# A change to a kernel

A Trainium2 kernel in Tile. Each change is traced through the code before it is run; then its result is given, and at the end why.

## The reference

~~~python
import numpy as np
import jax
import jax.numpy as jnp
def _softmax(x, axis=-1):
    return jax.nn.softmax(x, axis=axis)
def _gelu(x):
    return jax.nn.gelu(x, approximate=True)
def _silu(x):
    return jax.nn.silu(x)
def _sigmoid(x):
    return jax.nn.sigmoid(x)
def _layernorm(x, axis=-1, eps=1e-05):
    m = jnp.mean(x, axis=axis, keepdims=True)
    v = jnp.var(x, axis=axis, keepdims=True)
    return (x - m) / jnp.sqrt(v + eps)
def _scatter_add(tgt, idx, src, axis=0):
    return tgt.at[idx].add(src)
def _segment_sum(src, seg, n):
    return jax.ops.segment_sum(src, seg, n)
kernel_name = 'mk_gnn_resnorm_d1_gnn_r8_f15b8b'
def setup_inputs(seed: int=0):
    np.random.seed(seed)
    _w = jnp.asarray
    def _rec_inputs():
        import jax
        import jax.numpy as jnp
        _gk = jax.random.key(seed)
        x = -0.0002117 + 1 * jax.random.normal(jax.random.fold_in(_gk, 1), (6250, 256), jnp.float32)
        src = jax.random.randint(jax.random.fold_in(_gk, 2), (100000,), 0, 6250, jnp.int32)
        dst = jnp.minimum((6250 * jax.random.uniform(jax.random.fold_in(_gk, 3), (100000,)) ** 2.0).astype(jnp.int32), 49999)
        _o = jnp.argsort(dst, stable=True)
        src = src[_o]
        dst = dst[_o]
        return (x, src, dst)
    x, src, dst = _rec_inputs()
    def _L0_gnn_setup():
        import jax, jax.numpy as jnp
        import numpy as np
        N_NODES = 12500
        N_EDGES = 200000
        NFEAT, NHID, NCLASS = (256, 512, 256)
        def _init_params(key):
            ks = jax.random.split(key, 8)
            s = 0.02
            p = {'W1a': jax.random.normal(ks[0], (NFEAT, NHID), jnp.float32) * s, 'b1a': jnp.zeros((NHID,), jnp.float32), 'W1b': jax.random.normal(ks[1], (NHID, NHID), jnp.float32) * s, 'b1b': jnp.zeros((NHID,), jnp.float32), 'W2a': jax.random.normal(ks[2], (NHID, NHID), jnp.float32) * s, 'b2a': jnp.zeros((NHID,), jnp.float32), 'W2b': jax.random.normal(ks[3], (NHID, NCLASS), jnp.float32) * s, 'b2b': jnp.zeros((NCLASS,), jnp.float32), 'eps1': jnp.zeros((), jnp.float32), 'eps2': jnp.zeros((), jnp.float32)}
            return p
        def _gin_agg(h, src, dst, eps, n_nodes):
            agg = jax.ops.segment_sum(h[src], dst, num_segments=n_nodes)
            return (1.0 + eps) * h + agg
        key = jax.random.key(seed)
        kx, ke, kp = jax.random.split(key, 3)
        x = jax.random.normal(kx, (N_NODES, NFEAT), jnp.float32)
        edge_index = jax.random.randint(ke, (2, N_EDGES), 0, N_NODES, jnp.int64)
        inp = {'x': x, 'edge_index': edge_index}
        inp.update(_init_params(kp))
        return inp
    _L0_gnn_all = _L0_gnn_setup()
    _L0_gnn_in = {k: v for k, v in _L0_gnn_all.items() if k in ('W1a', 'b1a', 'W1b', 'b1b', 'W2a', 'b2a', 'W2b', 'b2b', 'eps1', 'eps2')}
    del _L0_gnn_all
    return {'x': x, 'src': src, 'dst': dst, 'L0_gnn_W1a': _L0_gnn_in['W1a'], 'L0_gnn_b1a': _L0_gnn_in['b1a'], 'L0_gnn_W1b': _L0_gnn_in['W1b'], 'L0_gnn_b1b': _L0_gnn_in['b1b'], 'L0_gnn_W2a': _L0_gnn_in['W2a'], 'L0_gnn_b2a': _L0_gnn_in['b2a'], 'L0_gnn_W2b': _L0_gnn_in['W2b'], 'L0_gnn_b2b': _L0_gnn_in['b2b'], 'L0_gnn_eps1': _L0_gnn_in['eps1'], 'L0_gnn_eps2': _L0_gnn_in['eps2']}
def reference(x, src, dst, L0_gnn_W1a, L0_gnn_b1a, L0_gnn_W1b, L0_gnn_b1b, L0_gnn_W2a, L0_gnn_b2a, L0_gnn_W2b, L0_gnn_b2b, L0_gnn_eps1, L0_gnn_eps2):
    import jax
    import jax.numpy as jnp
    def _L0_gnn_ref(x, edge_index, W1a, b1a, W1b, b1b, W2a, b2a, W2b, b2b, eps1, eps2):
        import jax, jax.numpy as jnp
        import numpy as np
        N_NODES = 12500
        N_EDGES = 200000
        NFEAT, NHID, NCLASS = (256, 512, 256)
        def _init_params(key):
            ks = jax.random.split(key, 8)
            s = 0.02
            p = {'W1a': jax.random.normal(ks[0], (NFEAT, NHID), jnp.float32) * s, 'b1a': jnp.zeros((NHID,), jnp.float32), 'W1b': jax.random.normal(ks[1], (NHID, NHID), jnp.float32) * s, 'b1b': jnp.zeros((NHID,), jnp.float32), 'W2a': jax.random.normal(ks[2], (NHID, NHID), jnp.float32) * s, 'b2a': jnp.zeros((NHID,), jnp.float32), 'W2b': jax.random.normal(ks[3], (NHID, NCLASS), jnp.float32) * s, 'b2b': jnp.zeros((NCLASS,), jnp.float32), 'eps1': jnp.zeros((), jnp.float32), 'eps2': jnp.zeros((), jnp.float32)}
            return p
        def _gin_agg(h, src, dst, eps, n_nodes):
            agg = jax.ops.segment_sum(h[src], dst, num_segments=n_nodes)
            return (1.0 + eps) * h + agg
        src, dst = (edge_index[0], edge_index[1])
        n = x.shape[0]
        h = _gin_agg(x, src, dst, eps1, n)
        h = jax.nn.relu(h @ W1a + b1a)
        h = jax.nn.relu(h @ W1b + b1b)
        h = _gin_agg(h, src, dst, eps2, n)
        h = jax.nn.relu(h @ W2a + b2a)
        out = h @ W2b + b2b
        return out
    edge_index = jnp.stack([src, dst])
    x = _layernorm(x + _L0_gnn_ref(x, edge_index, L0_gnn_W1a, L0_gnn_b1a, L0_gnn_W1b, L0_gnn_b1b, L0_gnn_W2a, L0_gnn_b2a, L0_gnn_W2b, L0_gnn_b2b, L0_gnn_eps1, L0_gnn_eps2), axis=-1)
    return x
~~~

## The kernel

This version passes the check below. Parts that the changes do not touch are left out, as marked.

~~~python
import math
from contextlib import ExitStack
import concourse.bass as bass
import concourse.tile as tile
from concourse import mybir
from concourse.masks import make_identity
from concourse._compat import with_exitstack
F32 = mybir.dt.float32
I32 = mybir.dt.int32
F16 = mybir.dt.float16
BF16 = mybir.dt.bfloat16
AF = mybir.ActivationFunctionType
ALU = mybir.AluOpType
AX = mybir.AxisListType
P = 128
EPS_LN = 1e-5
GRP = 20
PARTS = 4
SLOTS = 32
BURST = 4
PIECES = 6
HEAVY = (6, 5)
# ... lines 23 to 29 stand in the diff
ACCS = 8
LAG = 7
BLOCKS = 2
BANKS = 8
BANK = 512
SPREAD = 5.0
TILES = 2
# ... lines 37 to 45 left out
def span(N, E, e, n, sigmas, extra=0):
    per = E * E / (2.0 * N * e)
    root = (sigmas + math.sqrt(sigmas * sigmas + 4 * n)) / 2
    return root * root / per + 1 + extra
def counted(N, E, tiles):
    def node(e):
        return N * min((e + deviation(e, E)) / E, 1.0) ** 2
    total = 0
    while (
        node((total + PARTS) * P) < tiles * P
        and span(N, E, (total + PARTS) * P, P, SIGMAS) <= W
    ):
        total += PARTS
    taken, at = [], 0
    for n in (8, 4, 2, 1):
        a = at
        while at + n <= total and span(N, E, (at + n) * P, n * P, SIGMAS) <= W:
            at += n
        if at > a:
            taken.append((a, at, n))
    return total, taken
def steps(N, E, taken, tiles):
    def reached(c):
        return N * min((c * P + deviation(c * P, E)) / E, 1.0) ** 2
    todo = sorted(((c, n) for a, b, n in taken for c in range(a, b, n)), reverse=True)
    return todo, [
        max(i for i, (c, n) in enumerate(todo) if reached(c + n) >= t * P) for t in range(tiles)
    ]
def lowest_from(N, E, nodes, chunks):
    c = 0
    while c < chunks and N * max((c * P - deviation(c * P, E)) / E, 0.0) ** 2 < nodes:
        c += 1
    return c
def places(N, E, c, chunks):
    def node(e, side):
        return N * min(max((e + side * deviation(e, E)) / E, 0.0), 1.0) ** 2
# ... lines 82 to 94 left out
def spread(groups, N, E, work, dense):
# ... lines 96 to 100 left out
    low, high = 0.0, max(per) + work / sum(chunks)
    for _ in range(60):
        level = (low + high) / 2
        if sum(n * max(level - p, 0.0) for n, p in zip(chunks, per)) < work:
            low = level
# ... lines 106 to 126 left out
):
    nc = tc.nc
    N, D = x.shape
    E = src.shape[0]
    H = w1a.shape[1]
    KD, KH = D // P, H // P
    NT = -(-N // P)
    NCH = -(-E // P)
    NC, taken = counted(N, E, HEAVY[0])
    STEPS, END = steps(N, E, taken, HEAVY[0])
# ... lines 137 to 140 left out
    NG = len(groups)
# ... lines 142 to 153 left out
    const = ctx.enter_context(tc.tile_pool(name="const", bufs=1))
    dram = ctx.enter_context(tc.tile_pool(name="dram", bufs=1, space=bass.MemoryType.DRAM))
    h1 = dram.tile([N, H], F32, name="h1")
# ... lines 157 to 176 left out
    numbers = const.tile([P, NT * W], mybir.dt.float16, name="numbers")
    nc.gpsimd.iota(numbers, pattern=[[1, NT * W]], base=0, channel_multiplier=0,
                   allow_small_or_imprecise_dtypes=True)
    members = {}
    for g, (c0, h) in enumerate(groups):
# ... lines 182 to 189 left out
        for number in (1, 2)
# ... lines 191 to 210 left out
    def together(first, others):
        for o in others:
            tc.add_manual_dep(first.ins, o.ins.name, SYNC, reason="together")
# ... lines 214 to 218 left out
    with tc.tile_pool(name="prep", bufs=2) as prep, tc.tile_pool(
        name="prepp", bufs=2, space=bass.MemoryType.PSUM
    ) as prepp:
        first = prep.tile([P, P], F32, tag="first", name="first", bufs=1)
# ... lines 223 to 249 left out
        def load(a, to, c0):
            m = min(P, NCH - c0)
            raw = prep.tile([P, P], I32, tag="raw", name="raw", bufs=8)
            if c0 + m > full:
                nc.vector.memset(raw, 0)
                m1 = full - c0
                if m1:
                    nc.sync.dma_start(
                        raw[:m1], a[c0 * P : full * P].rearrange("(c e) -> c e", e=P)
                    )
                nc.sync.dma_start(
                    raw[m1 : m1 + 1, :rest], a[full * P :].rearrange("(c e) -> c e", c=1)
                )
            else:
                nc.sync.dma_start(
                    raw[:m], a[c0 * P : (c0 + m) * P].rearrange("(c e) -> c e", e=P)
                )
            rawf = prep.tile([P, P], F32, tag="rawf", name="rawf", bufs=4)
            nc.vector.tensor_copy(rawf[:m], raw[:m])
            tp = prepp.tile([P, P], F32, tag="tp", name="tp")
            nc.tensor.transpose(tp[:, :m], rawf[:m, :], ident[:m, :m])
            nc.vector.tensor_copy(to[:, c0 : c0 + m], tp[:, :m])
        at_first = sorted({c // P * P for i in range(PIECES) for c, _ in pieces[1][i][1]})
        for c0 in at_first:
# ... lines 274 to 276 left out
        for c0 in range(0, NCH, P):
            load(dst, dsti, c0)
        for c0 in range(0, NCH, P):
# ... lines 280 to 295 left out
        for g0, g1 in runs:
# ... lines 297 to 301 left out
            for j in range(PARTS):
                at = slice(j * SLOTS, (j + 1) * SLOTS)
# ... lines 304 to 326 left out
        wb = prep.tile([P, NG], I32, tag="wb", name="wb", bufs=1)
        nc.vector.tensor_scalar(wb, basei, P - 1, None, op0=ALU.bitwise_and)
        own = prep.tile([P, NG], F32, tag="own", name="own", bufs=1)
        nc.vector.scalar_tensor_tensor(own, wb, part, tb, op0=ALU.is_gt, op1=ALU.add)
# ... lines 331 to 356 left out
        room = prep.tile([P, 2, NG], F32, tag="room", name="room", bufs=1)
        nc.vector.tensor_tensor(room[:, 0, :], tb, lowest, op=ALU.subtract)
        nc.vector.tensor_tensor(room[:, 1, :], highest, most, op=ALU.subtract)
        nc.vector.tensor_reduce(worst[:, 2:4], room, axis=AX.X, op=ALU.min)
# ... lines 361 to 363 left out
        cp = prepp.tile([P, NC], F32, tag="cp", name="cp", bufs=1)
        nc.tensor.matmul(cp, first, dstf[:, :NC], start=True, stop=True)
        for a, b, n in taken:
            nc.vector.tensor_tensor(
                near[:, a:b].rearrange("p (s c) -> p s c", c=n),
                dstf[:, a:b].rearrange("p (s c) -> p s c", c=n),
                cp[:, a:b].rearrange("p (s c) -> p s c", c=n)[:, :, 0:1].to_broadcast(
# ... lines 371 to 375 left out
        nc.vector.tensor_scalar(start, start, RING * P - 1, None, op0=ALU.bitwise_and)
        nc.vector.tensor_reduce(worst[:, 4:5], near, axis=AX.X, op=ALU.max)
        nc.vector.tensor_reduce(worst[:, 5:6], near, axis=AX.X, op=ALU.min)
        nc.vector.tensor_scalar(bad[:, 4:5], worst[:, 4:5], float(W - 1), None, op0=ALU.is_gt)
        nc.vector.tensor_scalar(bad[:, 5:6], worst[:, 5:6], 0.0, None, op0=ALU.is_lt)
        ends = [STEPS[e][0] for e in END] + [NC]
        assert HEAVY[0] == HEAVY[1] or ends[HEAVY[1]] >= NC2
        for t in range(HEAVY[0]):
# ... lines 384 to 390 left out
        if NC > EXACT:
            apart = prep.tile([P, NC - EXACT], F32, tag="apart", name="apart", bufs=1)
            nc.vector.tensor_tensor(apart, dstf[:, EXACT:NC], dstf[:, : NC - EXACT], op=ALU.subtract)
            j = slice(7 + HEAVY[0], 8 + HEAVY[0])
            nc.vector.tensor_reduce(worst[:, j], apart, axis=AX.X, op=ALU.min)
            nc.vector.tensor_scalar(bad[:, j], worst[:, j], 1.0, None, op0=ALU.is_lt)
        if HEAVY[0] > RING:
            j = slice(8 + HEAVY[0], 9 + HEAVY[0])
            nc.vector.tensor_reduce(worst[:, j], dstf[:, LOW:NC], axis=AX.X, op=ALU.min)
            nc.vector.tensor_scalar(
                bad[:, j], worst[:, j], float((HEAVY[0] - RING) * P), None, op0=ALU.is_lt
            )
        fp = prepp.tile([1, 9 + HEAVY[0]], F32, tag="fp", name="fp", bufs=1)
        nc.tensor.matmul(fp, ones, bad, start=True, stop=True)
        fsum = prep.tile([1, 1], F32, tag="fsum", name="fsum", bufs=1)
        nc.vector.tensor_reduce(fsum, fp, axis=AX.X, op=ALU.add)
        nc.vector.tensor_copy(flag, fsum)
    e1 = const.tile([P, 2], F32, name="e1")
# ... lines 409 to 424 stand in the diff
        nc.scalar.dma_start(b1a_s, b1a.rearrange("(k p) -> p k", p=P))
        nc.scalar.dma_start(b2a_s, b2a.rearrange("(k p) -> p k", p=P))
    b1b_s = const.tile([P, H], F32, name="b1b_s")
    nc.scalar.dma_start(b1b_s, b1b.partition_broadcast(P))
    lneps = const.tile([P, 1], F32, name="lneps")
    nc.vector.memset(lneps, EPS_LN)
    def rows(t):
        return min(P, N - t * P)
    def thirds(to, of):
        nc.scalar.copy(to[0], of)
        nc.vector.tensor_tensor(of, of, to[0], op=ALU.subtract)
        nc.scalar.copy(to[1], of)
        nc.vector.tensor_tensor(to[2], of, to[1], op=ALU.subtract)
    def norm(pool, y, m, r):
# ... lines 439 to 446 left out
        o = pool.tile([P, D], F32, tag="o", name="o", bufs=3)
# ... lines 448 to 451 left out
    def ordered(ctx):
        odram = ctx.enter_context(
            tc.tile_pool(name="odram", bufs=1, space=bass.MemoryType.DRAM)
        )
        ctx.enter_context(tc.manual_schedule())
        ranges = [range(k, min(k + RANGE, NT)) for k in range(0, NT, RANGE)]
        kept = [
            odram.tile([len(ranges), P, RANGE, n * P], F16, name=f"kept{i}")
# ... lines 460 to 466 stand in the diff
                return range(lo[g] if number == 1 else max(lo[g], tiles), hi[g] + 1)
            first_use, last_use = {}, {}
            for k, g in enumerate(order):
                for t in reach(g):
                    first_use.setdefault(t, k)
                    last_use[t] = k
            heavy = list(range(tiles))
            ts = [t for t in range(tiles, NT) if last_use[t] < len(order) - 1]
            tail = [t for t in range(tiles, NT) if last_use[t] == len(order) - 1]
            blocks = [l[i : i + TILES] for l in (heavy, ts, tail) for i in range(0, len(l), TILES)]
            kk = width // P
            edge = ctx.enter_context(tc.tile_pool(name=f"edge{number}", bufs=3))
            dense = ctx.enter_context(tc.tile_pool(name=f"dense{number}", bufs=2))
            psum = ctx.enter_context(
                tc.tile_pool(name=f"psum{number}", bufs=1, space=bass.MemoryType.PSUM)
# ... lines 482 to 489 left out
            if number == 2:
                late = edge.tile([P, PIECES * BURST * D], F32, name="late", bufs=1)
                places.append(late)
            sels = {}
            once = number == 1
            left = {
                t: (0 if t >= tiles else 1 if once else len(ranges)) for t in range(NT)
            }
            turned = {}
            uses = {t: 0 for t in range(NT)}
            for g in order:
                for t in reach(g):
                    uses[t] += 1
            def whole(ts):
                return sum(rows(t) == P for t in ts)
            def seed(ts):
                while len(held) >= ACCS:
                    if not blockwise.todo:
                        due(all=True)
                    assert blockwise.todo
# ... lines 510 to 512 left out
                a = edge.tile([P, TILES, width], F32, tag="acc", name="acc", bufs=ACCS)
                n = whole(ts)
                if n:
                    nc.sync.dma_start(
                        a[:, :n, :],
                        table[ts[0] * P : (ts[0] + n) * P, :].rearrange("(k p) d -> p k d", p=P),
# ... lines 519 to 527 left out
            def select(g):
                if g in sels:
                    return
                c0, h = groups[g]
# ... lines 532 to 603 left out
            def block(ts):
# ... lines 605 to 617 left out
                zt = dense.tile([P, kk, TILES * P], F32, tag="zt", name="zt")
                for i, t in enumerate(ts):
                    m = rows(t)
                    pt = place(kk * P, whole=True)
                    a = acc.pop(t)
                    for k in range(kk):
# ... lines 624 to 626 left out
                    def turn(ap, t=t, i=i, m=m):
                        to = zt[:, :, i * P : i * P + m]
                        ap = ap.rearrange("p (k j) -> p k j", j=P)[:, :, :m]
                        if t in turned:
                            nc.vector.tensor_tensor(to, ap, turned[t][:, :, :m], op=ALU.add)
# ... lines 632 to 636 left out
                    yield 0.11 * kk
                while pending:
                    yield None
                ht = dense.tile([P, KH, TILES * P], F32, tag="ht", name="ht")
                for f in range(KH):
                    ph = place(TILES * P, whole=True)
                    for k in range(kk):
                        nc.tensor.matmul(
                            ph[0][:, :nb], wa[:, k, f * P : (f + 1) * P], zt[:, k, :nb],
                            start=(k == 0), stop=(k == kk - 1),
                        )
                    result(ph, lambda ap, f=f: nc.scalar.activation(
                        ht[:, f, :nb], ap[:, :nb], AF.Relu, bias=ba[:, f : f + 1]
                    ))
                    yield 0.00167 * kk * nb
                while pending:
                    yield None
                for i, t in enumerate(ts):
                    m = rows(t)
                    po = place(wide, whole=True)
                    for f in range(KH):
                        nc.tensor.matmul(
                            po[0][:m], ht[:, f, i * P : i * P + m], wb[:, f, :],
                            start=(f == 0), stop=(f == KH - 1),
                        )
                    result(po, lambda ap, t=t, m=m, i=i: finish(dense, t, m, ap, i, early))
                    yield 0.00167 * KH * wide
# ... lines 664 to 675 stand in the diff
                            xr[:, :n, :],
                            table[ks[0] * P : (ks[0] + n) * P, :].rearrange("(k p) d -> p k d", p=P),
                        )
                    if n < len(ks):
                        nc.sync.dma_start(xr[: rows(ks[n]), n, :], table[ks[n] * P : N, :])
                    units.append((ks, n, xr))
                return units
            def pieces_of(units):
# ... lines 684 to 690 stand in the diff
                        b = min(a + at_once, n)
                        thirds([xp[:, i, a:b, :] for i in range(3)], xr[:, a:b, :])
                    if n < len(ks):
                        m = rows(ks[n])
                        thirds([xp[:m, i, n, :] for i in range(3)], xr[:m, n, :])
                    for j, k in enumerate(ks):
# ... lines 697 to 730 stand in the diff
                        nc.vector.tensor_tensor(acc[t], ap, acc[t], op=ALU.add)
                        left[t] -= 1
# ... lines 733 to 744 stand in the diff
                        ci = dense.tile([P, RANGE, m], F16, tag="ci", name="ci", bufs=3)
                        nc.sync.dma_start(ci[:, : len(ks), :], kept[1][r, :, : len(ks), :])
# ... lines 747 to 753 stand in the diff
                ready(0)
                sums = [place(n) for _ in range(kk)]
                if high:
                    more = place(kk * m, whole=True)
                for r, ks in enumerate(ranges):
                    bring(r + 2)
                    if r + 1 < len(ranges):
                        loaded[r + 1] = load(r + 1)
                    nc.sync.dma_start(
                        kept[0][r, :, : len(ks), :], at[:, ks[0] : ks[0] + len(ks), :n]
                    )
                    for j, k in enumerate(ks):
                        if j == len(ks) // 2:
# ... lines 767 to 773 stand in the diff
                                )
                                if high:
                                    nc.tensor.matmul(
                                        more[0][:, f * m : (f + 1) * m], x_,
                                        aside_[r][: rows(k), j, :],
                                        start=(k == 0 and h == 0 and f == 0),
                                        stop=(k == NT - 1 and h == 2 and f == kk - 1),
                                        skip_group_check=True,
                                    )
                        yield COLUMN * 3 * kk * (n + m)
                result = edge.tile([P, kk, n + m], F32, name="turned", bufs=1)
                todo = kk + bool(high)
                def kept_all():
                    nonlocal todo
                    todo -= 1
                    if not todo:
                        for i, t in enumerate(heavy):
                            turned[t] = result[:, :, i * P : (i + 1) * P]
                            left[t] -= 1
                for f in range(kk):
                    def keep(ap, f=f):
                        nc.scalar.copy(result[:, f, :n], ap)
                        kept_all()
                    complete(sums[f])
                    take_later(sums[f], keep)
                if high:
                    def keep_more(ap):
                        nc.scalar.copy(result[:, :, n:], ap.rearrange("p (f c) -> p f c", c=m))
                        kept_all()
# ... lines 803 to 813 stand in the diff
                spot = edge.tile([P, NC], F32, tag="spot", name="spot", bufs=1)
                nc.vector.tensor_copy(spot, si)
                nc.vector.scalar_tensor_tensor(
                    spot, spot, float(W), near, op0=ALU.mult, op1=ALU.add
                )
# ... lines 819 to 833 stand in the diff
                        ready.append((a, b, made))
                def add(c, cs):
                    nonlocal added
                    v = nc.values_load(
                        start[0:1, c : c + 1], engines=[mybir.EngineType.DVE],
                        min_val=0, max_val=RING * P - 1,
                        skip_runtime_bounds_check_because="it is taken modulo RING * P",
                    )
                    to = at[:, :, bass.ds(v, W)]
                    nc.vector.tensor_tensor(
                        to, cs.rearrange("p (k w) -> p k w", w=W), to, op=ALU.add
                    )
                    added += 1
                def step():
                    c, n = todo.pop(0)
                    pc = place(NT * W)
                    for i in range(n):
                        a, b, made = ready.pop(0)
# ... lines 852 to 854 left out
                        if i < n - 1:
                            yield STEP
                    complete(pc)
                    take_later(pc, lambda ap: add(c, ap))
                    yield STEP + ADD
# ... lines 860 to 864 left out
                def set_aside():
                    m = (tiles - RING) * P
                    nc.vector.tensor_tensor(
                        at[:, :, :W], at[:, :, RING * P :], at[:, :, :W], op=ALU.add
                    )
                    for r, ks in enumerate(ranges):
                        here = at[:, ks[0] : ks[0] + len(ks), :m]
                        nc.sync.dma_start(kept[1][r, :, : len(ks), :], here)
                        later(3, lambda here=here: clear(here))
                        yield 0.3
                for _ in range(AHEAD):
                    make()
                yield 3.0
                for k in range(0, NT, 7):
                    nc.vector.memset(at[:, k : k + 7, :], 0)
                    yield 1.0
                done = 0
                def advance(upto):
                    nonlocal done
                    while done < upto:
                        done += 1
                        yield from step()
                apart = sum(c >= LOW for c, n in STEPS)
                if tiles > RING:
                    first = END[RING] + 1
                    assert first < apart
                    yield from advance(first)
                    away = set_aside()
                    for i in range(apart - first):
                        yield from advance(first + i + 1)
                        if added >= first and 2 * i >= apart - first:
                            yield next(away, 0.0)
                    while added < first:
                        yield 0.0
                    yield from away
                    while cleared < len(ranges):
                        yield 0.0
# ... lines 902 to 908 stand in the diff
                    self.credit = 0.0
                    self.todo = []
                    self.hands = hands
                    self.over = []
                def step(self):
                    for w in self.todo[: self.hands]:
                        if w not in self.over:
                            cost = next(w, self)
                            if cost is self:
                                self.over.append(w)
                            elif cost is not None:
                                self.credit -= cost
                                break
                    while self.todo and self.todo[0] in self.over:
                        self.over.remove(self.todo.pop(0))
                def pump(self):
                    self.credit = min(self.credit + self.rate, 4.0)
                    first = True
                    while self.credit > 0 and self.hands == 1 or self.credit > 0 and first:
                        first = False
# ... lines 929 to 932 left out
            unseeded = [b for b in blocks if b[0] >= tiles]
            waiting = list(blocks)
            if number == 2:
                for i in range(PIECES):
                    gathered[i] = gather(number, i, table, width, *places)
            for b in blocks:
                if b[0] < tiles:
                    seed(b)
            due(all=True)
            select(order[0])
            select(order[1])
            blockwise = Queue(4.0, BLOCKS)
            work = COLUMN * 3 * tiles * NT * width
            if number == 1:
                work += 8.0 + STEP * NC + ADD * len(STEPS)
                aside = counting()
            else:
                aside = products()
            rates = spread(
                groups[BEGIN[number - 1] :], N, E, PACES[number - 1] * work, 0.00167 * KH * (width + wide)
            )
# ... lines 954 to 960 stand in the diff
            for k, g in enumerate(order):
                while unseeded and (
                    first_use[unseeded[0][0]] <= k + (2 if groups[g][1] == 1 else 1)
# ... lines 964 to 969 stand in the diff
                sel, to = sels.pop(g)
                parts = [[c for c, b in members[g] if b == i] for i in range(PARTS)]
                while upto < len(pieces[number]) and pieces[number][upto][0] == g:
                    rows_, reads = gathered.pop(upto)
                    for j, (c, b) in enumerate(pieces[number][upto][1]):
                        mm = nc.tensor.matmul(
                            pm[0][b * SLOTS : (b + 1) * SLOTS],
                            sel[:, c - c0, :], rows_[:, j, :],
# ... lines 978 to 982 left out
                    gathered[upto + PIECES] = gather(number, upto + PIECES, table, width, *places)
                    for c, b in pieces[number][upto][1]:
# ... lines 985 to 988 left out
                def add_group(ap, g=g, to=to, parts=parts):
                    split = edge.tile([P, width], F32, tag="split", name="split", bufs=3)
                    used = SLOTS * sum(1 for p in parts if p)
                    nc.scalar.copy(split[:used], ap[:used])
                    def add(ap):
                        for t in reach(g):
                            nc.vector.scalar_tensor_tensor(
                                acc[t], ap, mask[:, t - lo[g], g : g + 1], acc[t],
                                op0=ALU.mult, op1=ALU.add,
                            )
                            uses[t] -= 1
                    def unite():
                        pu = place(width, whole=True)
                        nc.tensor.matmul(
                            pu[0], to[:used], split[:used], start=True, stop=True
                        )
                        take_later(pu, add)
                    later(2, unite)
                complete(pm)
                take_later(pm, add_group)
                if k + 2 < len(order):
# ... lines 1010 to 1019 stand in the diff
            h = dense.tile([P, H], F32, tag="h1r", name="h1r", bufs=3)
# ... lines 1021 to 1026 stand in the diff
            n = sum(rows(t) == P for t in ts)
            r = dense.tile([P, TILES, D], F32, tag="r", name="r")
            if n:
                nc.sync.dma_start(
                    r[:, :n, :],
                    x[ts[0] * P : (ts[0] + n) * P, :].rearrange("(k p) d -> p k d", p=P),
                )
            mv = dense.tile([P, TILES, 2], F32, tag="mv", name="mv")
            if n < len(ts):
                nc.sync.dma_start(r[: rows(ts[n]), n, :], x[ts[n] * P : N, :])
                nc.vector.memset(mv, 0.0)
            return r, mv
        def finish2(dense, t, m, po, i, early):
            r, mv = early
            y = r[:, i, :]
            nc.vector.tensor_tensor(y[:m], po[:m], y[:m], op=ALU.add)
            nc.vector.tensor_tensor(y[:m], y[:m], b2b_s[:m], op=ALU.add)
            st = dense.tile([P, 6], F32, tag="st", name="st", bufs=3)
            nc.vector.bn_stats(st[:m], y[:m])
            nc.vector.bn_aggr(mv[:m, i, :], st[:m])
        def conclude2(dense, ts, early):
            r, mv = early
            n = len(ts)
            sd = dense.tile([P, TILES], F32, tag="sd", name="sd")
            nc.scalar.activation(sd[:, :n], mv[:, :n, 1], AF.Sqrt, bias=lneps)
            yield 0.5
            rs = dense.tile([P, TILES], F32, tag="rs", name="rs")
            nc.vector.reciprocal(rs[:, :n], sd[:, :n])
            for i, t in enumerate(ts):
                m = rows(t)
# ... lines 1057 to 1059 left out
                )
                if m < P:
                    nc.sync.dma_start(out[t * P : N, :], r[:m, i, :])
            n = sum(rows(t) == P for t in ts)
            if n:
                nc.sync.dma_start(
                    out[ts[0] * P : (ts[0] + n) * P, :].rearrange("(k p) d -> p k d", p=P),
# ... lines 1067 to 1076 stand in the diff
            tc.tile_pool(name="gdram", bufs=1, space=bass.MemoryType.DRAM)
# ... lines 1078 to 1083 stand in the diff
        before = edge.tile([P, P], F32, name="before", bufs=1)
        nc.gpsimd.memset(before, 1.0)
        nc.gpsimd.affine_select(
            out=before, in_=before, pattern=[[-1, P]], compare_op=ALU.is_gt, fill=0.0,
            base=0, channel_multiplier=1,
        )
        spare = edge.tile([P, 1], F32, name="spare", bufs=1)
        nc.vector.tensor_scalar(spare, part, float(N + 1), None, op0=ALU.add)
        to = edge.tile([P, NCP], F32, name="to", bufs=1)
# ... lines 1093 to 1097 left out
        move = edge.tile([P, NCP], F32, name="move", bufs=1)
        nc.vector.tensor_scalar(move, to, -1.0, spare, op0=ALU.mult, op1=ALU.add)
        add_to = edge.tile([P, NCP], I32, name="add_to", bufs=1)
        zeros = edge.tile([P, 1600], F32, name="zeros", bufs=1)
        nc.vector.memset(zeros, 0.0)
        def zero(acc, width):
            flat = acc.rearrange("(p r) d -> p (r d)", p=P)
            total = ROWS // P * width
# ... lines 1106 to 1108 left out
        def zero_spare(acc, width):
            n = ROWS - N
            for r in range(0, n, P):
                m = min(P, n - r)
                nc.scalar.dma_start(acc[N + r : N + r + m, :], zeros[:m, :width])
        zero_spare(acc1[0], D)
        for a in acc1[1:]:
            zero(a, D)
        for t in range(NT):
            m = rows(t)
            r = dense.tile([P, D], F32, tag="r", name="r", bufs=3)
            nc.sync.dma_start(r[:m], x[t * P : t * P + m, :])
            s = dense.tile([P, D], F32, tag="seed1", name="seed1", bufs=3)
            nc.vector.tensor_scalar(s[:m], r[:m], e1[:m, 0:1], None, op0=ALU.mult)
            nc.sync.dma_start(acc1[0][t * P : t * P + m, :], s[:m])
        for a in acc2[1:]:
            zero(a, H)
        zero_spare(acc2[0], H)
        def aggregate(ctx, table, width, accs, find_rows):
            edge = ctx.enter_context(tc.tile_pool(name=f"gsums{width}", bufs=2))
            psum = ctx.enter_context(
                tc.tile_pool(name=f"gsump{width}", bufs=1, space=bass.MemoryType.PSUM)
# ... lines 1131 to 1134 left out
            def gather(c0):
                if c0 >= NCH:
                    return
                g = edge.tile([P, GGRP, width], F32, tag="g", name="g")
# ... lines 1139 to 1197 left out
        def mlp(ctx, accs, width, wa, ba, wb, wide, finish):
            psum = ctx.enter_context(
                tc.tile_pool(name=f"gmlp{width}", bufs=4, space=bass.MemoryType.PSUM)
            )
            kk = width // P
# ... lines 1203 to 1249 left out
        def finish1(r, m, po):
# ... lines 1251 to 1258 left out
        def finish2(r, m, po):
# ... lines 1260 to 1303 left out
~~~

## The check

Each version is built for the chip and then run in the instruction-level simulator with its race detector on. The run must end, and the outputs must be finite and agree with the reference within bounds. A version can fail by a data race, a semaphore race, a deadlock, NaN or inf, wrong values, a read of memory that it has not written, or a refusal by the build. The simulator fills memory that was never written with NaN and refuses most reads of bytes that still belong to an earlier tile. Tile gives a tile its slot at its first write; tiles of one tag take their slots in the order in which the code first writes them, while other ready work may be reordered; a deadlock over slots is found when the kernel is built. The race detector takes semaphore waits and drains, with what follows from them, as order. Queue order serves between TensorE's matmuls and transposes, except in the row-tile case below; on another engine it does not order a compute instruction's write after an earlier compute instruction's read, whatever the distance. It also counts as data races, when nothing orders them, two engines on one PSUM bank and 32-partition quadrant, reads included; two matmuls from different row tiles of one tiling mode into one bank and quadrant; and two Pool instructions in which different Q7 cores both read or both write the same 16 partitions, the cores being counted from each operand's start partition. A wait on an engine's compute instruction covers its earlier compute instructions. Most reads of SBUF or PSUM bytes last written under another tensor's name are refused, padding included.

## Change 1, to the kernel above

~~~diff
--- before.py
+++ after.py
@@ -23,7 +23,7 @@
 RING = 4
 W = 10
 RANGE = 4
-PACES = (1.4, 1.4)
+PACES = (1.15, 1.4)
 STEP = 0.6
 ADD = 0.5
 AHEAD = 4
@@ -409,16 +409,21 @@
     nc.scalar.dma_start(e1[:, 0:1], eps1.partition_broadcast(P))
     nc.scalar.dma_start(e1[:, 1:2], eps2.partition_broadcast(P))
     nc.vector.tensor_scalar(e1, e1, 1.0, None, op0=ALU.add)
-    def weight(pool, w, kk, width, name):
+    def weight(pool, queue, w, kk, width, name):
         t = pool.tile([P, kk, width], F32, name=name)
-        (nc.scalar if pool is const else nc.sync).dma_start(t, w.rearrange("(k p) f -> p k f", p=P))
+        queue.dma_start(t, w.rearrange("(k p) f -> p k f", p=P))
         return t
     def second(pool):
         t = pool.tile([P, D], F32, name="b2b_s")
         nc.sync.dma_start(t, b2b.partition_broadcast(P))
-        return weight(pool, w2a, KH, H, "w2a_s"), weight(pool, w2b, KH, D, "w2b_s"), t
-    w1a_s = weight(const, w1a, KD, H, "w1a_s")
-    w1b_s = weight(const, w1b, KH, H, "w1b_s")
+        return (
+            weight(pool, nc.sync, w2a, KH, H, "w2a_s"), weight(pool, nc.sync, w2b, KH, D, "w2b_s"), t
+        )
+    def first_two(pool):
+        return (
+            weight(pool, nc.scalar, w1a, KD, H, "w1a_s"),
+            weight(pool, nc.scalar, w1b, KH, H, "w1b_s"),
+        )
     b1a_s = const.tile([P, KH], F32, name="b1a_s")
     b2a_s = const.tile([P, KH], F32, name="b2a_s")
     with nc.allow_non_contiguous_dma(reason="biases, one value per partition"):
@@ -460,7 +465,62 @@
             for i, n in enumerate((min(RING, HEAVY[0]), HEAVY[0] - RING)) if n > 0
         ]
         AWAY = max(HEAVY[1] - RING, 0)
-        def layer(number, ctx, table, width, scale, wa, ba, wb, wide, prepare, finish, conclude):
+        COLS = RING * P + W
+        PAIR = RANGE // 2
+        LATE = HEAVY[1] * P
+        sizes = [PAIR * H * 2, 3 * PAIR * H, RANGE * LATE]
+        shared = ctx.enter_context(tc.tile_pool(name="shared", bufs=1))
+        room = shared.tile(
+            [P, max(NT * COLS, 4 * sizes[0] + 4 * sizes[1] + 2 * sizes[2])], F16, name="room"
+        )
+        at = room[:, : NT * COLS].rearrange("p (k c) -> p k c", c=COLS)
+        def shelf(i, n):
+            a = 4 * sum(sizes[:i]) + n * sizes[i]
+            return room[:, a : a + sizes[i]]
+        fetched, counts_of, cut = {}, {}, {}
+        written = set()
+        line = [r for r in range(len(ranges)) if ranges[r][0] >= HEAVY[0]]
+        line += [r for r in range(len(ranges)) if r not in line]
+        def pair_of(i, u):
+            ks = ranges[line[i]][u * PAIR : (u + 1) * PAIR] if i < len(line) else ()
+            return ks, min(len(ks), max(N // P - ks[0], 0)) if ks else 0
+        def fetch_rows(i):
+            for u in range(2):
+                ks, n = pair_of(i, u)
+                if not ks:
+                    continue
+                assert all(k in written for k in ks)
+                xr = shelf(0, i % 2 * 2 + u).bitcast(F32).rearrange("p (k d) -> p k d", d=H)
+                if n:
+                    nc.sync.dma_start(
+                        xr[:, :n, :],
+                        h1[ks[0] * P : (ks[0] + n) * P, :].rearrange("(k p) d -> p k d", p=P),
+                    )
+                if n < len(ks):
+                    nc.sync.dma_start(xr[: rows(ks[n]), n, :], h1[ks[n] * P : N, :])
+                fetched[i, u] = xr
+        def fetch_counts(i):
+            if i < len(line):
+                r = line[i]
+                n = len(ranges[r])
+                first = min(RING, HEAVY[1])
+                ci = shelf(2, i % 2).rearrange("p (k c) -> p k c", c=LATE)
+                nc.sync.dma_start(ci[:, :n, : first * P], kept[0][r, :, :n, : first * P])
+                if AWAY:
+                    nc.sync.dma_start(ci[:, :n, first * P :], kept[1][r, :, :n, : AWAY * P])
+                counts_of[i] = ci
+        def cut_pair(i, u):
+            if (i, u) in fetched:
+                xr = fetched.pop((i, u))
+                xp = shelf(1, i % 2 * 2 + u).bitcast(BF16)
+                xp = xp.rearrange("p (h k d) -> p h k d", h=3, d=H)
+                for j, k in enumerate(pair_of(i, u)[0]):
+                    m = rows(k)
+                    thirds([xp[:m, h, j, :] for h in range(3)], xr[:m, j, :])
+                    cut[k] = xp[:m, :, j, :]
+        def layer(
+            number, ctx, table, width, scale, wa, ba, wb, wide, prepare, finish, conclude, ahead
+        ):
             tiles = HEAVY[number - 1]
             order = list(range(BEGIN[number - 1], NG))
             def reach(g):
@@ -664,12 +724,11 @@
                 while pending:
                     yield None
                 yield from conclude(dense, ts, early)
-            UNIT = RANGE if number == 1 else RANGE // 2
             def load(r):
                 units = []
-                for u in range(0, len(ranges[r]), UNIT):
-                    ks = ranges[r][u : u + UNIT]
-                    xr = dense.tile([P, UNIT, width], F32, tag="xr", name="xr", bufs=2 if once else 3)
+                for u in range(0, len(ranges[r]), RANGE):
+                    ks = ranges[r][u : u + RANGE]
+                    xr = dense.tile([P, RANGE, width], F32, tag="xr", name="xr", bufs=2)
                     n = min(len(ks), N // P - ks[0])
                     if n:
                         nc.sync.dma_start(
@@ -684,7 +743,7 @@
                 found = {}
                 for ks, n, xr in units:
                     xp = dense.tile(
-                        [P, 3, UNIT, width], BF16, tag="xp", name="xp", bufs=2 * RANGE // UNIT
+                        [P, 3, RANGE, width], BF16, tag="xp", name="xp", bufs=2
                     )
                     at_once = max(2 * P // width * 2, 1)
                     for a in range(0, n, at_once):
@@ -697,34 +756,23 @@
                         found[k] = xp[: rows(k), :, j, :]
                 return found
             def products():
-                turns = [(r, t) for r in range(len(ranges)) for t in heavy]
-                loaded, cut, factors = {}, {}, {}
-                first = min(RING, tiles)
-                def fetch(r):
-                    if r >= len(ranges) or r in loaded:
-                        return
-                    loaded[r] = load(r)
-                    n = len(ranges[r])
-                    ci = dense.tile([P, RANGE, tiles * P], F16, tag="ci", name="ci", bufs=2)
-                    nc.sync.dma_start(ci[:, :n, : first * P], kept[0][r, :, :n, : first * P])
-                    if tiles > RING:
-                        nc.sync.dma_start(ci[:, :n, first * P :], kept[1][r, :, :n, : AWAY * P])
-                    factors[r] = ci
-                fetch(0)
                 yield 0.0
-                for i, (r, t) in enumerate(turns):
+                for i, t in [(i, t) for i in range(len(line)) for t in heavy]:
+                    r = line[i]
                     if t == heavy[0]:
-                        fetch(r + 1)
-                    for k in (r, turns[min(i + 2, len(turns) - 1)][0]):
-                        if k not in cut:
-                            cut[k] = pieces_of(loaded[k])
-                    ci = factors[r]
+                        fetch_counts(i + 1)
+                        fetch_rows(i + 2)
+                    if t == heavy[min(1, tiles - 1)]:
+                        cut_pair(i + 1, 0)
+                    if t == heavy[min(3, tiles - 1)]:
+                        cut_pair(i + 1, 1)
+                    ci = counts_of[i]
                     ks = ranges[r]
                     pm = place(width)
                     for j, k in enumerate(ks):
                         for h in range(3):
                             nc.tensor.matmul(
-                                pm[0], ci[: rows(k), j, t * P : (t + 1) * P], cut[r][k][:, h, :],
+                                pm[0], ci[: rows(k), j, t * P : (t + 1) * P], cut[k][:, h, :],
                                 start=(j == 0 and h == 0), stop=(j == len(ks) - 1 and h == 2),
                             )
                     def add_product(ap, t=t):
@@ -733,12 +781,12 @@
                     complete(pm)
                     take_later(pm, add_product)
                     yield COLUMN * 3 * len(ks) * width
-            def turned_products(at):
+            def turned_products():
                 low, high = heavy[:RING], heavy[RING:]
                 n, m = len(low) * P, len(high) * P
                 assert kk * m <= BANK
                 loaded = {0: load(0)}
-                cut, aside_ = {}, {}
+                cut_, aside_ = {}, {}
                 def bring(r):
                     if high and r < len(ranges):
                         ks = ranges[r]
@@ -747,7 +795,7 @@
                         aside_[r] = ci
                 def ready(r):
                     if r < len(ranges):
-                        cut[r] = pieces_of(loaded.pop(r))
+                        cut_[r] = pieces_of(loaded.pop(r))
                 bring(0)
                 bring(1)
                 yield 0.0
@@ -767,7 +815,7 @@
                             ready(r + 1)
                         for f in range(kk):
                             for h in range(3):
-                                x_ = cut[r][k][:, h, f * P : (f + 1) * P]
+                                x_ = cut_[r][k][:, h, f * P : (f + 1) * P]
                                 nc.tensor.matmul(
                                     sums[f][0], x_, at[: rows(k), k, :n],
                                     start=(k == 0 and h == 0), stop=(k == NT - 1 and h == 2),
@@ -803,11 +851,9 @@
                     take_later(more, keep_more)
             def counting():
                 assert tiles <= 2 * RING
-                room = RING * P + W
-                at = edge.tile([P, NT, room], F16, tag="at", name="at", bufs=1)
                 si = edge.tile([P, NC], I32, tag="si", name="si", bufs=1)
                 nc.vector.tensor_scalar(si, srcs[:, :NC], P - 1, None, op0=ALU.bitwise_and)
-                low = edge.tile([P, NC], F32, tag="low", name="low", bufs=1)
+                low = edge.tile([P, NC], F16, tag="low", name="low", bufs=1)
                 nc.vector.tensor_copy(low, si)
                 si = edge.tile([P, NC], I32, tag="si", name="si", bufs=1)
                 nc.vector.tensor_scalar(si, srcs[:, :NC], 7, None, op0=ALU.arith_shift_right)
@@ -819,15 +865,23 @@
                 todo = list(STEPS)
                 tomake = [c + i for c, n in todo for i in range(n)]
                 ready = []
+                firsts = {}
+                assert NC % AHEAD == 0
                 added = 0
                 def make():
                     if tomake:
                         c = tomake.pop(0)
-                        a = edge.tile([P, P], F16, tag="ca", name="ca", bufs=AHEAD + 2)
+                        if c // AHEAD not in firsts:
+                            a = edge.tile([P, AHEAD, P], F16, tag="ca", name="ca", bufs=4)
+                            c0 = c // AHEAD * AHEAD
+                            nc.vector.tensor_tensor(
+                                a, numbers[:, :P].unsqueeze(1).to_broadcast([P, AHEAD, P]),
+                                low[:, c0 : c0 + AHEAD].unsqueeze(2).to_broadcast([P, AHEAD, P]),
+                                op=ALU.is_equal,
+                            )
+                            firsts[c // AHEAD] = a
                         b = edge.tile([P, NT * W], F16, tag="cb", name="cb", bufs=AHEAD + 2)
-                        nc.vector.tensor_scalar(
-                            a, numbers[:, :P], low[:, c : c + 1], None, op0=ALU.is_equal
-                        )
+                        a = firsts[c // AHEAD][:, c % AHEAD, :]
                         made = nc.vector.tensor_scalar(
                             b, numbers, spot[:, c : c + 1], None, op0=ALU.is_equal
                         )
@@ -902,7 +956,7 @@
                 yield from advance(len(STEPS))
                 while added < len(STEPS):
                     yield 0.0
-                yield from turned_products(at)
+                yield from turned_products()
             class Queue:
                 def __init__(self, rate, hands=1):
                     self.rate = rate
@@ -954,7 +1008,7 @@
             beside = Queue(rates[0])
             beside.todo.append(aside)
             if number == 2:
-                for _ in range(12):
+                for _ in range(10):
                     beside.step()
             both = (blockwise, beside)
             upto = 0
@@ -964,6 +1018,8 @@
                     or len(held) < ACCS and first_use[unseeded[0][0]] <= k + 5
                 ):
                     seed(unseeded.pop(0))
+                if k >= len(order) - 4 and ahead and not beside.todo:
+                    ahead.pop(0)()
                 c0, h = groups[g]
                 beside.rate = rates[k]
                 pm = place(width)
@@ -1010,10 +1066,14 @@
                     n = len(members[order[k + 1]])
                     later(n // 2 if n > PARTS else 0, lambda k=k: select(order[k + 2]))
             while any(q.todo for q in both) or waiting:
+                if ahead and not beside.todo:
+                    ahead.pop(0)()
                 for q in both:
                     q.step()
                     tick()
             due(all=True)
+            for a in ahead:
+                a()
         def prepare1(dense, ts):
             return None
         def finish1(dense, t, m, po, i, early):
@@ -1021,6 +1081,7 @@
             nc.vector.tensor_tensor(h[:m], po[:m], b1b_s[:m], op=ALU.add)
             nc.scalar.activation(h[:m], h[:m], AF.Relu)
             nc.scalar.dma_start(h1[t * P : t * P + m, :], h[:m])
+            written.add(t)
         def conclude1(dense, ts, early):
             return iter(())
         def prepare2(dense, ts):
@@ -1067,10 +1128,21 @@
                     r[:, :n, :],
                 )
         with ExitStack() as inner:
-            layer(1, inner, x, D, e1[:, 0:1], w1a_s, b1a_s, w1b_s, H, prepare1, finish1, conclude1)
+            w1a_s, w1b_s = first_two(inner.enter_context(tc.tile_pool(name="first", bufs=1)))
+            ahead = [
+                lambda: (fetch_rows(0), fetch_counts(0)), lambda: fetch_rows(1),
+                lambda: None, lambda: cut_pair(0, 0), lambda: cut_pair(0, 1),
+            ]
+            layer(
+                1, inner, x, D, e1[:, 0:1], w1a_s, b1a_s, w1b_s, H, prepare1, finish1, conclude1,
+                ahead,
+            )
         with ExitStack() as inner:
             w2a_s, w2b_s, b2b_s = second(inner.enter_context(tc.tile_pool(name="second", bufs=1)))
-            layer(2, inner, h1[:, :], H, e1[:, 1:2], w2a_s, b2a_s, w2b_s, D, prepare2, finish2, conclude2)
+            layer(
+                2, inner, h1[:, :], H, e1[:, 1:2], w2a_s, b2a_s, w2b_s, D, prepare2, finish2,
+                conclude2, [],
+            )
     def general(ctx):
         ctx.enter_context(tc.manual_schedule())
         gdram = ctx.enter_context(
@@ -1078,6 +1150,7 @@
         )
         edge = ctx.enter_context(tc.tile_pool(name="gedge", bufs=3))
         dense = ctx.enter_context(tc.tile_pool(name="gdense", bufs=2))
+        w1a_s, w1b_s = first_two(ctx.enter_context(tc.tile_pool(name="gfirst", bufs=1)))
         w2a_s, w2b_s, b2b_s = second(ctx.enter_context(tc.tile_pool(name="gsecond", bufs=1)))
         acc1 = [gdram.tile([ROWS, D], F32, name=f"acc1_{k}") for k in range(NACC)]
         acc2 = [gdram.tile([ROWS, H], F32, name=f"acc2_{k}") for k in range(NACC)]
~~~

### Trace

1. Hunks in order.
 - `PACES` changes the layer 1 pacing.
 - `weight` takes a queue. `w1a_s` and `w1b_s` leave `const` for `first_two`.
 - `ordered` gains one F16 tile `room`, its view `at`, `shelf`, `line`, and three helpers: `fetch_rows`, `fetch_counts`, `cut_pair`.
 - `load` and `pieces_of` use RANGE with 2 buffers.
 - `products` reads shelves instead of the tags xr, xp and ci.
 - `turned_products` takes `at` from outside and renames `cut` to `cut_`.
 - `counting` drops its own `at`, makes `low` F16, and builds "ca" four chunks at a time with bufs=4.
 - Layer 2 runs 10 first steps instead of 12.
 - `ahead` callbacks run late in layer 1, and `finish1` records `written`.
 - `general` loads its own first weights.

2. Sizes of `room`. N=6250 gives NT=49, and COLS=4*128+10=522, so `at` needs 25578 elements. H=512, PAIR=2 and LATE=640 give sizes 2048, 3072 and 2560. The shelves need 8192+12288+5120=25600 elements, so `room` is 51200 bytes. `shelf(0,3)` ends at 8192. `shelf(1,0)` starts at 8192 and `shelf(1,3)` ends at 20480. `shelf(2,1)` is 23040..25600. No shelf overlaps another, and the end is exact.

3. Views. `shelf(0,·).bitcast(F32)` has 1024 fp32 elements, k=2 by d=512, and starts at a multiple of 4096 bytes, so it is aligned. The BF16 shelf has 3072 elements = 3*2*512. The count shelf is 4*640. All are views of one tile, so every read stays under the name `room`.

4. Does a dynamic slice of `at` still fit? The value is at most 511, and 511+10=521, inside 522. `set_aside` adds columns 512..521 into 0..9, which matches. The memsets cover k=0,7,...,42, seven rows each, which is 49.

5. Who still uses `at` when a shelf is first written? The callbacks need `not beside.todo`, so the `counting` generator has ended. It ends after `while added < len(STEPS)`, after `cleared` reached every range, and after `turned_products` issued all its matmuls and the `kept[0]` DMAs. The later `keep` calls read PSUM only. Every access to `at` therefore stands earlier in the code, in the same tile, and the dependence tracker orders the shelf DMA behind them. The waits point backward only, so the sync queue gains no cycle.

6. Does `assert all(k in written ...)` hold? `line` takes ranges starting at 6 or later: 2..12, then 0 and 1. The callbacks need only tiles 8..15. Tile 15 ends at node 2048, about sqrt(0.328)=0.573 of 782 chunks, near chunk 448. The last four groups of up to 20 chunks start at chunk 702 or later, and the non-heavy blocks must already have recycled their slots, since `ACCS` is 8 and heavy blocks hold three. The exact block scheduling lines are left out, but the printed ones give a wide lead. By layer 2, `waiting` is empty and `due(all=True)` has run, so all 49 tiles are in `written`.

7. h1 rows: `nc.scalar.dma_start(h1...)` writes and `nc.sync.dma_start` reads one DRAM tile. The Trainium skill's DMA page says queues give no completion order, so a semaphore is needed. The tile dependence supplies it, because the write precedes the read in code.

8. Last range: line[10] is range 12 with tile 48. `pair_of(10,0)` gives n=min(1,0)=0, so rows(48)=106 rows load. Pair 1 is empty and is skipped, and `cut_pair` skips it as absent. The matmul uses `ci[:106,...]` against `cut[48]` of 106 rows, so no unwritten row is read.

9. Counts: `kept[0]` holds 512 columns per k, and `[:512]` is read. `kept[1]` holds 256, of which 128 are read into 512..639. Both were written for all ranges in layer 1, by `turned_products` and `set_aside`.

10. Rotation in `products`, 13 lines of 5 tiles. At i=0, t=0: counts of line 1 go to slot 1 and rows of line 2 to slots 0 and 1. Those row slots held line 0, already cut by `ahead`, whose leftovers run in `for a in ahead: a()`. At t=1 and t=3, line 1 is cut into xp slots 2 and 3. At i=6, `cut_pair(7)` writes slots 2 and 3, whose line 5 matmuls were all issued earlier. Counts of line 7 go to slot 1 after line 5's use. At i=11, rows of line 13 are absent and line 12 is cut. At i=12 nothing is fetched. No pending later reader loses data.

11. Batched "ca": `tomake` runs over descending steps, ascending inside. NC is a multiple of 4 because `total += PARTS`, so `c0+4` stays within NC. Steps of 8 and 4 start at multiples of 4, and the 2s and 1s stay in one group's run, so each group's chunks are consecutive. The window of made and unused chunks is about 4 to 6, spanning at most three groups. Four slots suffice, with no slot cycle.

12. Values and operands: `low` is src & 127, exact in F16. `numbers[:, :P]` holds 0..127 in F16. `tensor_tensor` with is_equal on two broadcast [P,4,P] inputs in SBUF gives the same 0/1 rows. `made` is the later Vector instruction, and a wait on it covers the "ca" write.

13. Precision: `thirds` is applied per tile to fp32 rows loaded afresh. The order of accumulation over ranges changes only by rounding.

14. Space. Layer 2 drops xr 12288 + xp 24576 + ci 10240 = 47104 bytes and w1 12288, and adds 51200: 8192 fewer. Layer 1 adds 44 for `room` and 4096-1536=2560 for "ca", less 2*NC for `low` (about 550): roughly 2 KiB growth. The total cannot be formed because tiles are left out.

15. Weights: `first` closes with the first `inner`, after the last layer 1 matmul in code. `second` may reuse its bytes, and the pool release orders that. `general` defines its own pair before its use.

16. Forecast: the riskiest access is the fp32 `fetch_rows` DMA into bytes that `at` held. `not beside.todo` closes it, together with the single tile `room`. What remains is the unseen total of layer 1 space and the tracker's handling of bitcast views. A pass is expected.

Verdict before the run: it passes the check (chance of passing: 79 in 100).

### Result

The version passed the check.

## Why change 1 passed

A near version produced NaN or inf:

~~~text
NonfiniteError: h1_60 has 131072 nan elements, 100%
~~~

From that version to this one (the hunks that bear on the fault; 2 others are left out):

~~~diff
--- before.py
+++ after.py
@@ -479,13 +479,17 @@
             return room[:, a : a + sizes[i]]
         fetched, counts_of, cut = {}, {}, {}
-        def pair_of(r, u):
-            ks = ranges[r][u * PAIR : (u + 1) * PAIR]
+        written = set()
+        line = [r for r in range(len(ranges)) if ranges[r][0] >= HEAVY[0]]
+        line += [r for r in range(len(ranges)) if r not in line]
+        def pair_of(i, u):
+            ks = ranges[line[i]][u * PAIR : (u + 1) * PAIR] if i < len(line) else ()
             return ks, min(len(ks), max(N // P - ks[0], 0)) if ks else 0
-        def fetch_rows(r):
+        def fetch_rows(i):
             for u in range(2):
-                ks, n = pair_of(r, u) if r < len(ranges) else ((), 0)
+                ks, n = pair_of(i, u)
                 if not ks:
                     continue
-                xr = shelf(0, r % 2 * 2 + u).bitcast(F32).rearrange("p (k d) -> p k d", d=H)
+                assert all(k in written for k in ks)
+                xr = shelf(0, i % 2 * 2 + u).bitcast(F32).rearrange("p (k d) -> p k d", d=H)
                 if n:
                     nc.sync.dma_start(
@@ -1076,4 +1082,5 @@
             nc.scalar.activation(h[:m], h[:m], AF.Relu)
             nc.scalar.dma_start(h1[t * P : t * P + m, :], h[:m])
+            written.add(t)
         def conclude1(dense, ts, early):
             return iter(())
~~~

The place most likely to break is `fetch_rows` running inside layer 1, before all of `h1` exists. A heavy tile (0 to 5) has `left[t]` set to 1, and only `kept_all` clears it, at the end of `turned_products`. Its dense block and its `h1` store therefore come after that. The `ahead` callbacks start once `beside.todo` is empty, close to the same moment.

The near version fetched ranges 0 and 1 there, which are tiles 0 to 7. Its message counts 131072 NaN elements, all of the operand. That is 2 * 128 * 512, exactly one `PAIR` of tiles; likely the fetch of tiles 0 and 1, whose rows no instruction had yet written. The message does not name the instruction.

`line` takes ranges with `ranges[r][0] >= HEAVY[0]` first, so the early callbacks read tiles 8 to 15. Ranges 0 and 1 come last, inside layer 2, after the `waiting` loop has finished every block. `assert all(k in written for k in ks)` with `written.add(t)` proves at build that each store stands earlier in code, so Tile can order the read behind it. The rule comes from the check: memory never written is NaN. A dependence on a later write cannot supply the data.

On a chip. No chip run of this version is shown, and a pass in the simulator leaves that open.

The trace in hindsight. The forecast was right. Step 6 decided it: it asked whether the rows are in `written` and found tiles 8 to 15 early, heavy ranges last. Recounted: 49*522=25578, shelves 25600, 47104+12288-51200=8192, 44+2560 less 2*NC, chunk 448 against 702 or later. Step 6 rested partly on left-out block scheduling, step 11 on the left-out calls of `make`, step 14 on an unformed total; the pass settles the assertion, the slots and the space for this build. Step 16 ranked the reuse of `at` bytes above the `h1` order, which is where the near version broke.

To carry over. When a prefetch for the next layer moves into the layer that produces its table, list which tiles are written last and check that each early read stands after its store in code.
